# A change to a kernel

A Trainium2 kernel in raw Bass. Each change is traced through the code before it is run; then its result is given, and at the end why.

## The inputs

From the reference program:

~~~python
kernel_name = 'mk_seq_postln_d1_jaxref_r8_bf76f9'
_drawn_inputs = setup_inputs
def setup_inputs(seed: int=0):
    np.random.seed(seed)
    _w = jnp.asarray
    def _L0_attn_setup():
        import jax, jax.numpy as jnp
        import numpy as np
        DIM = 128
        HEADS = 16
        HEAD_DIM = DIM // HEADS
        FEAT = 32
        B, N = (4, 512)
        def _elu1(x):
            return jnp.where(x > 0, x + 1.0, jnp.exp(x))
        key = jax.random.key(seed)
        k_x, k_qkv, k_proj, k_wo, k_bo = jax.random.split(key, 5)
        x = jax.random.normal(k_x, (B, N, DIM), dtype=jnp.float32)
        w_qkv = jax.random.normal(k_qkv, (DIM, 3 * DIM), dtype=jnp.float32) * (1.0 / np.sqrt(DIM))
        proj_matrix = jax.random.normal(k_proj, (HEADS, HEAD_DIM, FEAT), dtype=jnp.float32) * (1.0 / np.sqrt(HEAD_DIM))
        w_out = jax.random.normal(k_wo, (DIM, DIM), dtype=jnp.float32) * (1.0 / np.sqrt(DIM))
        b_out = jax.random.normal(k_bo, (DIM,), dtype=jnp.float32) * 0.01
        return {'x': x, 'w_qkv': w_qkv, 'proj_matrix': proj_matrix, 'w_out': w_out, 'b_out': b_out}
    _L0_attn_in = _L0_attn_setup()
    def _L0_ffn_setup():
        import jax, jax.numpy as jnp
        import numpy as np
        EPS = 1e-12
        def _l2norm(v):
            n = jnp.sqrt(jnp.sum(v * v, axis=-1, keepdims=True))
            return v / jnp.maximum(n, EPS)
        key = jax.random.key(seed)
        ks = jax.random.split(key, 6)
        B, S, D, F, E = (2, 256, 128, 512, 8)
        std = 0.02
        return {'x': jax.random.normal(ks[0], (B, S, D), jnp.float32), 'Wp': jax.random.normal(ks[1], (D, D), jnp.float32) * (1.0 / np.sqrt(D)), 'sim_matrix': jax.random.normal(ks[2], (E, D), jnp.float32) * std, 'temperature': jnp.asarray(1.0, jnp.float32), 'W1': jax.random.normal(ks[3], (E, D, F), jnp.float32) * (1.0 / np.sqrt(D)), 'b1': jnp.zeros((E, F), jnp.float32), 'W2': jax.random.normal(ks[4], (E, F, D), jnp.float32) * (1.0 / np.sqrt(F)), 'b2': jnp.zeros((E, D), jnp.float32)}
    _L0_ffn_in = _L0_ffn_setup()
    _d = {'L0_attn_x': _L0_attn_in['x'], 'L0_attn_w_qkv': _L0_attn_in['w_qkv'], 'L0_attn_proj_matrix': _L0_attn_in['proj_matrix'], 'L0_attn_w_out': _L0_attn_in['w_out'], 'L0_attn_b_out': _L0_attn_in['b_out'], 'L0_ffn_Wp': _L0_ffn_in['Wp'], 'L0_ffn_sim_matrix': _L0_ffn_in['sim_matrix'], 'L0_ffn_temperature': _L0_ffn_in['temperature'], 'L0_ffn_W1': _L0_ffn_in['W1'], 'L0_ffn_b1': _L0_ffn_in['b1'], 'L0_ffn_W2': _L0_ffn_in['W2'], 'L0_ffn_b2': _L0_ffn_in['b2']}
    _x0 = _d['L0_attn_x']
    _d['L0_attn_x'] = jax.random.normal(jax.random.fold_in(jax.random.key(seed), 1), (8, 512, 128), dtype=_x0.dtype)
    del _x0
    return _d
def setup_inputs(seed=0):
    import zlib
    import numpy as np
    out = dict(_drawn_inputs(seed))
    spreads = {'L0_ffn_b1': (0.0, 0.1), 'L0_ffn_b2': (0.0, 0.1)}
    factors = {}
    for name, (base, spread) in spreads.items():
        noise = np.random.default_rng([zlib.crc32(name.encode()), seed]).standard_normal(out[name].shape)
        drawn = base * np.exp(spread * noise) if base else spread * noise
        out[name] = jnp.asarray(drawn.astype(out[name].dtype))
    for name, factor in factors.items():
        out[name] = (out[name] * factor).astype(out[name].dtype)
    return out
~~~

## The kernel

This version passes the check below. Parts that the changes do not touch are left out, as marked.

~~~python
from contextlib import ExitStack
import concourse.bass as bass
from concourse import mybir
F32 = mybir.dt.float32
F32R = mybir.dt.float32r
BF16 = mybir.dt.bfloat16
U32 = mybir.dt.uint32
I32 = mybir.dt.int32
ALU = mybir.AluOpType
ACT = mybir.ActivationFunctionType
AX = mybir.AxisListType
def build_layer(nc, x, w_qkv, proj_matrix, w_out, b_out, wp, sim, temperature, w1, b1, w2, b2, out, comb_dram):
    SEQS, N, D = x.shape
    HEADS, HD, FEAT = proj_matrix.shape
    E, _, F = w1.shape
    P = 128
    T = N // P
    NF = HEADS * FEAT
    FC = NF // P
    HC = HEADS // FC
    VW = HD + 1
    KC = HC * VW
    CH = F // P
    GW = D + E
# ... lines 25 to 31 left out
    EARLY = 4
    N1 = -(-(2 * N * EARLY - E * (P - 1)) // P)
    N2 = NT - N1
    SEGS = SEQS * E
    BIG = 1.0e9
    MAGIC = 12582912.0
    HALF_UP = 127.0 / 128 - 63.5 / 128
    HALF_DOWN = -63.5 / 128
    CW = F + CH
    BW = CW + D
    XR = 16
    YR = 12
    LOOK = 4
    WR = 3
    XB = 4
# ... lines 47 to 56 stand in the diff
    C_AT = {0: 47, 1: 51, 2: 55, 3: 59, 4: 63, 5: 67, 6: 71}
    C_AGGR, C_SHIFT, C_ROWS, C_STORE = 6, 9, 10, 13
    with ExitStack() as ctx:
        def sb(name, shape, dt=F32):
            return ctx.enter_context(nc.sbuf_tensor(name, shape, dt))
        def sem(name):
            return ctx.enter_context(nc.semaphore(name))
        xs_dram = nc.dram_tensor("routed_rows", (E * CAP, XW), F32, kind="Internal").ap()
        y_dram = nc.dram_tensor("expert_rows", (PAIRS, D), F32, kind="Internal").ap()
        ident = sb("ident", [P, P])
        tri, ones_b = sb("tri", [P, P], BF16), sb("ones_b", [P, P], BF16)
        iota8 = sb("iota8", [P, T, 2, E])
        iota_i = sb("iota_i", [P, T, 2, E], I32)
        head_mask = sb("head_mask", [P, HEADS])
        kv_mask = sb("kv_mask", [P, HC])
# ... lines 72 to 94 left out
        gate_w = sb("gate_w", [P, GW])
# ... lines 96 to 106 left out
        q_feat = sb("q_feat", [P, FC, N])
        kv_t = sb("kv_t", [P, 2, HC, FEAT])
        kv_bd = sb("kv_bd", [P, FC, HC, VW])
# ... lines 110 to 112 left out
        attnT = sb("attnT", [P, N])
# ... lines 114 to 118 left out
        x2T = sb("x2T", [P, N])
# ... lines 120 to 127 left out
        member = sb("member", [P, T + 1, E], BF16)
        pos0 = sb("pos0", [P, SEQS + 1, E])
        pos = sb("pos", [P, T, E])
# ... lines 131 to 167 left out
        pair = [ctx.enter_context(nc.psum_tensor(f"pair{i}", [P, 2, N], F32)) for i in range(2)]
        B = [pair[0][:, 0, :], pair[0][:, 1, :], pair[1][:, 0, :], pair[1][:, 1, :]]
        B += [ctx.enter_context(nc.psum_tensor(f"bank{i}", [P, N], F32))[:, :] for i in range(4, 8)]
        s_in_qkv, s_in_wo, s_in_gate, s_in_bias, s_in_w2 = (
            sem("s_in_" + n) for n in ("qkv", "wo", "gate", "bias", "w2"))
        s_in_w1 = sem("s_in_w1")
        s_const = sem("s_const")
        s_dest = sem("s_dest")
# ... lines 176 to 181 left out
        s_gfold, s_gw = sem("s_gfold"), sem("s_gw")
        s_x_in = [sem(f"s_x_in{i}") for i in range(XB)]
        s_xT, s_xT_sb, s_xT_hi, s_xT_lo = sem("s_xT"), sem("s_xT_sb"), sem("s_xT_hi"), sem("s_xT_lo")
        s_v, s_v_sb = sem("s_v"), sem("s_v_sb")
# ... lines 186 to 190 left out
        s_x2T, s_x2T_sb = sem("s_x2T"), sem("s_x2T_sb")
        s_gate, s_sq, s_nc, s_in_norm = sem("s_gate"), sem("s_sq"), sem("s_nc"), sem("s_in_norm")
        s_scores, s_best, s_gap, s_tanh = sem("s_scores"), sem("s_best"), sem("s_gap"), sem("s_tanh")
        s_route, s_member, s_rank = sem("s_route"), sem("s_member"), sem("s_rank")
        s_pos, s_slots = sem("s_pos"), sem("s_slots")
        s_sc0, s_sc1, s_bump = sem("s_sc0"), sem("s_sc1"), sem("s_bump")
        s_list1, s_tab1 = sem("s_list1"), sem("s_tab1")
        s_list2, s_tab2, s_pad_row = sem("s_list2"), sem("s_tab2"), sem("s_pad_row")
        s_pads = sem("s_pads")
        s_xt = [sem(f"s_xt{i}") for i in range(XR)]
        s_tT, s_tT_sb = sem("s_tT"), sem("s_tT_sb")
        s_up, s_w1_t, s_gelu = sem("s_up"), sem("s_w1_t"), sem("s_gelu")
        s_down, s_y = sem("s_down"), sem("s_y")
        s_ysc = [sem(f"s_ysc{i}") for i in range(YR)]
        s_yb = [sem("s_yb0"), sem("s_yb1")]
        s_yb_last = [sem(f"s_yb_last{t}") for t in range(T)]
        s_z0, s_z, s_st2 = sem("s_z0"), sem("s_z"), sem("s_st2")
        s_ln2, s_rs2, s_nm2, s_norm = sem("s_ln2"), sem("s_rs2"), sem("s_nm2"), sem("s_norm")
        s_out = [sem(f"s_out{i}") for i in range(ZR)]
        x_view = x.rearrange("s (p t) d -> s p t d", t=T)
        out_view = out.rearrange("s (p t) d -> s p t d", t=T)
# ... lines 212 to 219 stand in the diff
        def listed(i):
            return (tab1, i) if i < N1 else (tab2, i - N1)
        def wait_listed(eng, i):
            if i == 0:
                eng.wait_ge(s_tab1, 1)
            if i == N1:
                eng.wait_ge(s_tab2, 1)
        block = ctx.enter_context(nc.Block())
        @block.sync
        def _(sp):
            def load_x(s):
                wait_if(sp, s_ln1, 4 * (s - XB) + 1)
                sp.dma_start(x_tok[:, s % XB, :, :], x_view[s]).then_inc(s_x_in[s % XB], 16)
            def load_tile(i):
# ... lines 234 to 307 left out
        def _(pool):
# ... lines 309 to 370 left out
            nc.gpsimd.memset(tri[:, :], 1.0).then_inc(s_dest, 1)
            nc.gpsimd.memset(ones_b[:, :], 1.0).then_inc(s_dest, 1)
            nc.gpsimd.memset(member[:, T, :], 0.0).then_inc(s_dest, 1)
# ... lines 374 to 384 left out
            nc.gpsimd.affine_select(out=tri[:, :], in_=tri[:, :], compare_op=ALU.is_gt, fill=0.0, base=0,
                                    pattern=[[1, P]], channel_multiplier=-1).then_inc(s_dest, 1)
            nc.gpsimd.tensor_copy(part_f[:, :], part_i[:, :]).then_inc(s_dest, 1)
            nc.gpsimd.tensor_copy(pos0[:, 0, :], e_cap[:, :]).then_inc(s_dest, 1)
# ... lines 389 to 428 left out
        def _(pe):
# ... lines 430 to 433 left out
            def transpose_x(s):
                pe.wait_ge(s_x_in[s % XB], 16 * (s // XB) + 16)
                for t in range(T):
                    mm = nc.tensor.transpose(B[4][:, cols(t)], x_tok[:, s % XB, t, :], ident[:, :])
                mm.then_inc(s_xT, 1)
            def values(s):
                pe.wait_ge(s_xT_sb, s + 1)
                for t in range(T):
                    mm = nc.tensor.matmul(B[4][:, cols(t)], xT[:, s % 2, cols(t)], wqkv_raw[:, 2 * D:3 * D],
                                          start=True, stop=True)
                mm.then_inc(s_v, 1)
            def keys(s, i, j):
# ... lines 446 to 449 left out
                t = cols(2 * i + j)
                mm = three(pair[1 - i][:, j, :], xT_hi[:, s % 2, t], xT_lo[:, s % 2, t], wk_hi[:, :], wk_lo[:, :])
                if j == 1:
                    mm.then_inc(s_pre, 1)
            def queries(s, i, j):
                if j == 0:
                    pe.wait_ge(s_relu, 4 * s + i + 1)
                c = cols(2 * i + j)
                mm = three(pair[1 - i][:, j, :], wq_hi[:, c], wq_lo[:, c], xT_hi[:, s % 2, :], xT_lo[:, s % 2, :])
                if j == 1:
                    mm.then_inc(s_pre, 1)
            def sum_keys_values(s, i):
                if i == 0:
                    pe.wait_ge(s_feat, 4 * s + 2)
                    pe.wait_ge(s_v_sb, s + 1)
                at = slice(i * P, i * P + P)
                for t in range(T):
                    for c in range(FC):
                        rows = slice(c * HC * HD, (c + 1) * HC * HD)
                        w = v_sb[:, t, rows] if i == 0 else ones_f[:, :]
                        mm = nc.tensor.matmul(B[5][rows, at], w, k_feat[:, t, cols(c)], start=(t == 0),
                                              stop=(t == T - 1), tile_position=(0, c * HC * HD))
                if i == 1:
                    mm.then_inc(s_kv, 1)
            def transpose_sums(s):
                pe.wait_ge(s_kv_t, s + 1)
                pe.wait_ge(s_relu, 4 * s + 3)
                for i in range(2):
                    mm = nc.tensor.transpose(B[3][:, cols(i)], kv_t[:, i, :, :].rearrange("p h f -> p (h f)"),
                                             ident[:, :])
                mm.then_inc(s_kv_ps, 1)
            def numerators(s, t):
# ... lines 482 to 492 stand in the diff
            def transpose_attn(s):
                pe.wait_ge(s_attn, 2 * s + 2)
                for t in range(T):
                    mm = nc.tensor.transpose(B[6][:, cols(t)], attn[:, t, :, :].rearrange("p h i -> p (h i)"),
                                             ident[:, :])
                mm.then_inc(s_aT, 1)
# ... lines 499 to 508 stand in the diff
                for t in range(T):
                    mm = nc.tensor.matmul(B[7][:, cols(t)], attnT[:, cols(t)], wo[:, :], start=False, stop=(t == T - 1))
# ... lines 511 to 516 stand in the diff
            def gate(s, half):
                if half == 0:
# ... lines 519 to 526 stand in the diff
                                          start=True, stop=True)
                if half == 1:
# ... lines 529 to 540 stand in the diff
            def keep_warm(n, bank):
                for _ in range(n):
                    nc.tensor.transpose(bank[:, 0:P], ident[:, :], ident[:, :])
            pe.wait_ge(s_const, 10)
            keep_warm(4, B[0])
            pe.wait_ge(s_in_qkv, 32)
            for i in range(2):
                mm = nc.tensor.transpose(B[6][:, cols(i)], wqkv_raw[:, cols(i)], ident[:, :])
            mm.then_inc(s_wqkT_ps, 1)
            transpose_x(0)
            pe.wait_ge(s_wqkT, 1)
            pe.wait_ge(s_proj_bd, 1)
            for i in (1, 0):
                nc.tensor.matmul(B[7 if i else 5], wqkT[:, i, :], proj_bd[:, :, :].rearrange("p h f -> p (h f)"),
                                 start=True, stop=True).then_inc(s_fold, 1)
# ... lines 556 to 564 left out
            nc.tensor.matmul(B[6][:, P:P + E], sim_n[:, :], ident[0:E, 0:E], start=True, stop=True)
            nc.tensor.matmul(B[6][:, P + E:P + E + E * CH], b1_rows[:, :], ident[0:E * CH, 0:E * CH],
                             start=True, stop=True).then_inc(s_cols_ps, 1)
            pe.wait_ge(s_fold_lo, 2)
            for j in range(2):
                queries(0, 0, j)
            pe.wait_ge(s_v_sb, 1)
            transpose_x(1)
            queries(0, 1, 0)
            sum_keys_values(0, 0)
            queries(0, 1, 1)
            sum_keys_values(0, 1)
            pe.wait_ge(s_cols, 1)
            nc.tensor.matmul(B[7][:, 0:E], wp_raw[:, :], simT[:, :], start=True, stop=True).then_inc(s_gfold, 1)
            for s in range(1, SEQS):
# ... lines 580 to 611 stand in the diff
                nc.tensor.transpose(B[2][:, 0:P], xt[:, i % XR, 0:D], ident[:, :]).then_inc(s_tT, 1)
            def up(i):
                pe.wait_ge(s_w1_t, i + 1)
                pe.wait_ge(s_tT_sb, i + 1)
                wait_if(pe, s_gelu, i - 1)
                for c in range(CH):
                    mm = nc.tensor.matmul(B[i % 2][:, cols(c)], w1_t[:, i % WR, cols(c)], xtT[:, i % 2, :],
                                          start=True, stop=True)
                mm.then_inc(s_up, 1)
            def down(i):
                wait_listed(pe, i)
                tab, j = listed(i)
                offset = pe.value_load(tab[j:j + 1, 0:1], min_val=0, max_val=(E - 1) * F)
                pe.wait_ge(s_gelu, i + 1)
                wait_if(pe, s_y, i - 1)
                if i == 0:
                    pe.wait_ge(s_in_w2, 16)
                if i == 0:
                    pe.wait_ge(s_kv_bd, SEQS)
                if i == 1:
                    pe.wait_ge(s_attn, 2 * SEQS)
                for c in range(CH):
                    rows = w2_sb[:, c * D:]
                    mm = nc.tensor.matmul(B[3 + i % 2][:, 0:D], h[:, i % 2, cols(c)], rows[:, bass.ds(offset, D)],
                                          start=(c == 0), stop=(c == CH - 1))
# ... lines 637 to 656 stand in the diff
                    gate(SEQS - 1, 0)
                    gate(SEQS - 1, 1)
                if at == "rank7":
                    rank(SEQS - 1)
                if i < NT:
                    transpose_tile(i)
                if 0 <= i - 1 < NT:
                    up(i - 1)
                if 0 <= i - 2 < NT:
                    down(i - 2)
        @block.scalar
        def _(act):
            def load_table(function):
                nc.scalar.activation(table_probe[:, :], minus_half[:, 0:1], function)
            def take_x(s):
# ... lines 672 to 676 left out
            def exps(s, i):
                act.wait_ge(s_pre, 4 * s + i + 1)
                wait_if(act, s_feat, 4 * s + i - 1)
                src = pair[1 - i % 2][:, :, :].rearrange("p j n -> p (j n)")
                nc.scalar.activation(expo[:, i % 2, :], src, ACT.Exp)
                nc.scalar.activation(relu[:, i % 2, :], src, ACT.Relu).then_inc(s_relu, 1)
            def take_sums(s):
                act.wait_ge(s_kv_ps, s + 1)
                wait_if(act, s_num, 2 * s)
                sums = B[3][:, 0:2 * P].rearrange("p (k c j i) -> p k c j i", k=2, c=FC, j=HC)
                nc.scalar.activation(kv_bd[:, :, :, 0:HD], sums[:, 0, :, :, :], ACT.Copy)
                nc.scalar.activation(kv_bd[:, :, :, HD], sums[:, 1, :, :, 0], ACT.Copy).then_inc(s_kv_bd, 1)
            def attention_T(s):
                act.wait_ge(s_aT, s + 1)
                wait_if(act, s_mix, s)
                nc.scalar.activation(attnT[:, :], B[6], ACT.Copy).then_inc(s_attnT, 1)
            def take_x2(s):
                act.wait_ge(s_x2T, s + 1)
                wait_if(act, s_gate, s)
                nc.scalar.activation(x2T[:, :], B[6], ACT.Copy).then_inc(s_x2T_sb, 1)
            def square_norms(s):
                act.wait_ge(s_gate, s + 1)
                wait_if(act, s_nc, s)
                for t in range(T):
                    at = t % 2 * GW
                    ins = nc.scalar.activation(squares[:, t, :], B[7 if t < 2 else 5][:, at:at + D], ACT.Square,
# ... lines 703 to 714 left out
            nc.scalar.activation(wk_hi[:, :], B[7], ACT.Copy).then_inc(s_fold_hi, 1)
            act.wait_ge(s_fold, 2)
            nc.scalar.activation(wq_hi[:, :], B[5], ACT.Copy).then_inc(s_fold_hi, 1)
            exps(0, 0)
            exps(0, 1)
            act.wait_ge(s_cols_ps, 1)
            nc.scalar.activation(simT[:, :], B[6][:, P:P + E], ACT.Copy).then_inc(s_cols, 1)
            nc.scalar.activation(w1_sb[:, :, F:CW], B[6][:, P + E:P + E + E * CH].rearrange("p (e c) -> p e c", e=E),
                                 ACT.Copy).then_inc(s_b1_cols, 1)
            nc.scalar.activation(gate_w[:, 0:D], B[6][:, 0:D], ACT.Copy).then_inc(s_gw, 1)
            exps(0, 2)
            take_x(1)
            exps(0, 3)
            act.wait_ge(s_gfold, 1)
# ... lines 729 to 740 stand in the diff
                attention_T(r)
                exps(s, 2)
                if s + 1 < SEQS:
# ... lines 744 to 751 stand in the diff
                for c in range(CH):
                    ins = nc.scalar.activation(h[:, i % 2, cols(c)], B[i % 2][:, cols(c)], ACT.Gelu,
                                               bias=w1_t[:, i % WR, F + c:F + c + 1])
                ins.then_inc(s_gelu, 1)
            def last_rows(s, i):
                if i == 0:
                    act.wait_ge(s_nm2, s + 1)
                for t in (2 * i, 2 * i + 1):
                    ins = nc.scalar.activation(z[:, s % ZR, t, :], z[:, s % ZR, t, :], ACT.Identity,
                                               scale=rs2[:, s % 2, t:t + 1], bias=nm2[:, s % 2, t:t + 1])
# ... lines 762 to 770 stand in the diff
                if at == "x2T":
                    take_x2(SEQS - 1)
                if at == "squares7":
                    square_norms(SEQS - 1)
                if at == "tanh7":
                    gap_to_tanh(SEQS - 1)
                if 0 <= i - 1 < NT:
                    gelu(i - 1)
                for s in range(SEQS - 1):
                    if C_ROWS <= i - C_AT[s] < C_ROWS + 2:
                        last_rows(s, i - C_AT[s] - C_ROWS)
            for i in range(2):
                act.wait_ge(s_nm2, SEQS + i)
                last_rows(SEQS - 1, i)
        @block.vector
        def _(dve):
# ... lines 787 to 791 left out
            def take_values(s):
                dve.wait_ge(s_v, s + 1)
                wait_if(dve, s_kv, s)
                nc.vector.tensor_copy(v_sb[:, :, :].rearrange("p t d -> p (t d)"), B[4]).then_inc(s_v_sb, 1)
            def features(s, i):
                dve.wait_ge(s_relu, 4 * s + i + 1)
                if i < 2:
                    wait_if(dve, s_kv, s)
                    dst = k_feat[:, 2 * i:2 * i + 2, :]
                else:
                    wait_if(dve, s_num, s)
                    dst = q_feat[:, 2 * i - 4:2 * i - 2, :]
                nc.vector.scalar_tensor_tensor(
                    out=dst.rearrange("p j n -> p (j n)"), in0=expo[:, i % 2, :], scalar=1.0, in1=relu[:, i % 2, :],
                    op0=ALU.min, op1=ALU.add).then_inc(s_feat, 1)
            def mask_key_values(s):
                dve.wait_ge(s_kv, s + 1)
                wait_if(dve, s_kv_ps, s)
                nc.vector.tensor_tensor(kv_t[:, :, :, :],
                                        B[5][:, 0:2 * P].rearrange("p (k j f) -> p k j f", k=2, j=HC),
                                        kv_mask[:, :].unsqueeze(1).unsqueeze(3).broadcast_to([P, 2, HC, FEAT]),
                                        ALU.mult).then_inc(s_kv_t, 1)
# ... lines 814 to 820 stand in the diff
                dve.wait_ge(s_den, 4 * s + 2 * i + 1)
                nc.vector.reciprocal(inv_den[:, ts, :].rearrange("p t h -> p (t h)"),
                                     den[:, ts, :].rearrange("p t h -> p (t h)")).then_inc(s_den, 1)
                dve.wait_ge(s_den, 4 * s + 2 * i + 2)
                wait_if(dve, s_aT, s)
                nc.vector.tensor_tensor(
                    attn[:, ts, :, :].rearrange("p t h i -> p (t h) i"), v[:, :, 0:HD],
                    inv_den[:, ts, :].rearrange("p t h -> p (t h)").unsqueeze(2).broadcast_to([P, G, HD]), ALU.mult)\
                    .then_inc(s_attn, 1)
            def row_statistics(rows, stats, moments, biased, semaphore, base):
                for t in range(T):
                    ins = nc.vector.bn_stats(stats[:, t, :], rows(t))
                ins.then_inc(semaphore, 1)
                dve.wait_ge(semaphore, base + 1)
# ... lines 835 to 838 left out
                nc.vector.tensor_scalar(biased[:, :], moments[:, :, 1], LN_EPS, None, ALU.add).then_inc(semaphore, 1)
            def sum_and_statistics(s):
                dve.wait_ge(s_mix, s + 1)
                nc.vector.tensor_tensor(s1[:, :, :].rearrange("p t d -> p (t d)"), B[7],
                                        x_tok[:, s % XB, :, :].rearrange("p t d -> p (t d)"), ALU.add).then_inc(s_ln1, 1)
                dve.wait_ge(s_ln1, 4 * s + 1)
                row_statistics(lambda t: s1[:, t, :], st1, mv1, ve1, s_ln1, 4 * s + 1)
# ... lines 846 to 851 left out
            def guard_norms(s):
                dve.wait_ge(s_sq, s + 1)
                nc.vector.tensor_scalar(norm_c[:, :], norm_sq[:, :], NORM_EPS ** 2, None, ALU.max).then_inc(s_nc, 1)
            def top_two(s):
                dve.wait_ge(s_in_norm, s + 1)
                for i in range(2):
                    ins = nc.vector.tensor_tensor(
                        scores[:, 2 * i:2 * i + 2, :],
                        B[7 if i == 0 else 5][:, 0:2 * GW].rearrange("p (t g) -> p t g", g=GW)[:, :, D:GW],
                        inv_norm[:, 2 * i:2 * i + 2].unsqueeze(2).broadcast_to([P, 2, E]), ALU.mult)
                ins.then_inc(s_scores, 1)
                dve.wait_ge(s_scores, s + 1)
                for t in range(T):
                    ins = nc.vector.max(best[:, t, :], scores[:, t, :])
                ins.then_inc(s_best, 1)
                dve.wait_ge(s_best, s + 1)
                nc.vector.tensor_tensor(gap[:, :], best[:, :, 0], best[:, :, 1], ALU.subtract).then_inc(s_gap, 1)
                for t in range(T):
                    ins = nc.vector.max_index(best_i[:, t, :], best[:, t, :], scores[:, t, :])
                ins.then_inc(s_route, 1)
                dve.wait_ge(s_route, 2 * s + 1)
                nc.vector.tensor_tensor(chosen[:, :, :, :], iota8[:, :, :, :],
                                        best_i[:, :, 0:2].unsqueeze(3).broadcast_to([P, T, 2, E]), ALU.is_equal)\
                    .then_inc(s_route, 1)
                dve.wait_ge(s_route, 2 * s + 2)
                nc.vector.tensor_tensor(member[:, 0:T, :], chosen[:, :, 0, :], chosen[:, :, 1, :], ALU.add)\
                    .then_inc(s_member, 1)
            def weigh(s):
                dve.wait_ge(s_tanh, s + 1)
                nc.vector.tensor_scalar(probs[:, s, :, 0], gap_tanh[:, :], 0.5, 0.5, ALU.mult, ALU.add)
                nc.vector.tensor_scalar(probs[:, s, :, 1], gap_tanh[:, :], -0.5, 0.5, ALU.mult, ALU.add)
            def place(s):
# ... lines 884 to 892 stand in the diff
                                        pos[:, :, :].unsqueeze(2).broadcast_to([P, T, 2, E]), ALU.mult)\
                    .then_inc(s_pos, 1)
                dve.wait_ge(s_pos, 4 * s + 3)
                nc.vector.tensor_reduce(pos[:, :, 0:2], pick[:, :, :, :], AX.X, ALU.add).then_inc(s_pos, 1)
                dve.wait_ge(s_pos, 4 * s + 4)
                nc.vector.tensor_copy(slot_of[:, s, :, :], pos[:, :, 0:2]).then_inc(s_slots, 1)
            def first_list():
                dve.wait_ge(s_pos, 4 * (EARLY - 1) + 2)
                nc.vector.tensor_tensor(nf_a[:, :], pos0[:, EARLY, :], e_cap[:, :], ALU.subtract).then_inc(s_list1, 1)
                dve.wait_ge(s_list1, 1)
                nc.vector.tensor_scalar(nf_b[:, :], nf_a[:, :], 1.0 / P, HALF_DOWN, ALU.mult, ALU.add)\
                    .then_inc(s_list1, 1)
                dve.wait_ge(s_list1, 2)
                nc.vector.tensor_scalar(nf_a[:, :], nf_b[:, :], MAGIC, None, ALU.add).then_inc(s_list1, 1)
# ... lines 907 to 909 left out
                nc.vector.tensor_tensor_scan(c1[:, 1:E + 1], seg_one[:, 0:E], full[:, :], 0.0, ALU.mult, ALU.add)\
# ... lines 911 to 913 left out
                nc.vector.scalar_tensor_tensor(out=base1[:, :], in0=c1[:, 0:E], scalar=-float(P), in1=e_cap[:, :],
                                               op0=ALU.mult, op1=ALU.add).then_inc(s_list1, 1)
                nc.vector.tensor_scalar(nf_b[:, :], c1[:, 0:E], -1.0, float(N1), ALU.mult, ALU.add).then_inc(s_list1, 1)
# ... lines 917 to 924 left out
                nc.vector.tensor_reduce(sum1[:, :], val1[:, :, :], AX.X, ALU.add).then_inc(s_list1, 1)
# ... lines 926 to 928 left out
                nc.vector.scalar_tensor_tensor(out=tab1[:, 2:3], in0=part_f[:, :], scalar=float(P), in1=sum1[:, 1:2],
                                               op0=ALU.mult, op1=ALU.add).then_inc(s_list1, 1)
                dve.wait_ge(s_list1, 16)
                nc.vector.tensor_copy(tab1[:, 3:4], part_f[:, :]).then_inc(s_tab1, 1)
            def second_list(part):
                if part == 0:
                    nc.vector.tensor_tensor(cnt[:, :, :], pos0[:, :, :],
                                            e_cap[:, :].unsqueeze(1).broadcast_to([P, SEQS + 1, E]), ALU.subtract)\
                        .then_inc(s_list2, 1)
                    nc.vector.tensor_copy(pad_row[:, :], pos0[:, SEQS, :]).then_inc(s_pad_row, 1)
                    dve.wait_ge(s_list2, 1)
                    nc.vector.tensor_scalar(nt_a[:, :, :], cnt[:, :, :], 1.0 / P, HALF_UP, ALU.mult, ALU.add)\
                        .then_inc(s_list2, 1)
                if part == 1:
                    dve.wait_ge(s_list2, 2)
                    nc.vector.tensor_scalar(cnt[:, :, :], nt_a[:, :, :], MAGIC, None, ALU.add).then_inc(s_list2, 1)
# ... lines 945 to 949 left out
                if part == 2:
# ... lines 951 to 954 left out
                    nc.vector.tensor_tensor_scan(c2[:, 1:SEGS + 1], seg_one[:, :], seg[:, :], 0.0, ALU.mult, ALU.add)\
# ... lines 956 to 961 left out
                if part == 4:
                    dve.wait_ge(s_list2, 8)
                    nc.vector.scalar_tensor_tensor(
                        out=base2[:, 0:SEGS].rearrange("p (s e) -> p s e", e=E),
                        in0=rel2[:, :].rearrange("p (s e) -> p s e", e=E), scalar=float(P),
                        in1=e_cap[:, :].unsqueeze(1).broadcast_to([P, SEQS, E]), op0=ALU.mult, op1=ALU.add)\
                        .then_inc(s_list2, 1)
                    nc.vector.scalar_tensor_tensor(out=base2[:, SEGS:SEGS + 1], in0=part_f[:, :], scalar=-float(P),
                                                   in1=pos0[:, SEQS, E - 1:E], op0=ALU.mult, op1=ALU.add)\
# ... lines 971 to 973 left out
                if part == 5:
# ... lines 975 to 980 left out
                    nc.vector.tensor_reduce(sum2[:, :], val2[:, :, :], AX.X, ALU.add).then_inc(s_list2, 1)
                if part == 6:
# ... lines 983 to 985 left out
                    nc.vector.scalar_tensor_tensor(out=tab2[:, 2:3], in0=part_f[:, :], scalar=float(P), in1=sum2[:, 1:2],
                                                   op0=ALU.mult, op1=ALU.add).then_inc(s_list2, 1)
# ... lines 988 to 994 left out
            nc.vector.tensor_reduce(kv_mask[:, :], head_mask[:, :].rearrange("p (c j) -> p j c", c=FC), AX.X, ALU.add)\
# ... lines 996 to 1000 left out
            nc.vector.tensor_reduce(sim_s[:, 3:4], sim_sq[:, :], AX.X, ALU.add).then_inc(s_sim, 1)
# ... lines 1002 to 1006 left out
            take_values(0)
            dve.wait_ge(s_fold_hi, 2)
            nc.vector.tensor_tensor(wq_lo[:, :], B[5], wq_hi[:, :].bitcast(F32), ALU.subtract).then_inc(s_fold_lo, 1)
            dve.wait_ge(s_sim, 4)
            dve.wait_ge(s_sim_root, 1)
            nc.vector.tensor_scalar(sim_n[:, :], sim_raw[:, :], sim_s[:, 2:3], inv_temp[:, :], ALU.mult, ALU.mult)\
                .then_inc(s_sim, 1)
            features(0, 0)
            features(0, 1)
            features(0, 2)
            x_low(1)
            features(0, 3)
            dve.wait_ge(s_kv_mask, 1)
            mask_key_values(0)
# ... lines 1021 to 1044 stand in the diff
            def take_tile(i):
                dve.wait_ge(s_tT, i + 1)
                wait_if(dve, s_up, i - 1)
                nc.vector.tensor_copy(xtT[:, i % 2, :], B[2][:, 0:P]).then_inc(s_tT_sb, 1)
            def take_w1(i):
                wait_listed(dve, i)
                tab, j = listed(i)
                shift[i] = dve.value_load(tab[j:j + 1, 1:2], min_val=0, max_val=(E - 1) * BW)
                if i == 0:
                    dve.wait_ge(s_in_w1, 16)
                    dve.wait_ge(s_b1_cols, 1)
                wait_if(dve, s_gelu, i - WR + 1)
                nc.vector.tensor_copy(w1_t[:, i % WR, :], w1_flat[:, bass.ds(shift[i], CW)]).then_inc(s_w1_t, 1)
            def take_y(i):
                dve.wait_ge(s_down, i + 1)
# ... lines 1060 to 1064 left out
                nc.vector.tensor_tensor(y_sb[:, i % YR, :], B[3 + i % 2][:, 0:D], flat[:, bass.ds(shift[i], D)], ALU.add)\
                    .then_inc(s_y, 1)
                del shift[i]
            def weigh_first(s, t):
# ... lines 1069 to 1074 left out
                nc.vector.scalar_tensor_tensor(
                    out=z[:, s % ZR, t, :], in0=yb[:, s % 2, t, 0, :], scalar=probs[:, s, t, 0:1],
                    in1=x2[:, s * T + t, 0:D], op0=ALU.mult, op1=ALU.add).then_inc(s_z0, 1)
            def weigh_second(s, t):
                dve.wait_ge(s_z0, T * s + t + 1)
                nc.vector.scalar_tensor_tensor(
                    out=z[:, s % ZR, t, :], in0=yb[:, s % 2, t, 1, :], scalar=probs[:, s, t, 1:2],
                    in1=z[:, s % ZR, t, :], op0=ALU.mult, op1=ALU.add).then_inc(s_z, 1)
# ... lines 1083 to 1085 left out
            def last_moments(s):
# ... lines 1087 to 1092 left out
                nc.vector.tensor_scalar(ve2[:, s % 2, :], mv2[:, s % 2, :, 1], LN_EPS, None, ALU.add).then_inc(s_ln2, 1)
            def shift_rows(s):
                dve.wait_ge(s_rs2, s + 1)
                nc.vector.scalar_tensor_tensor(out=nm2[:, s % 2, :], in0=mv2[:, s % 2, :, 0], scalar=-1.0, in1=rs2[:, s % 2, :],
                                               op0=ALU.mult, op1=ALU.mult).then_inc(s_nm2, 1)
            def blend(s, k):
                if 0 <= k < T:
                    weigh_first(s, k)
                if 0 <= k - 1 < T:
                    weigh_second(s, k - 1)
                if 0 <= k - 2 < T:
                    last_stats(s, k - 2)
                if k == C_AGGR:
                    last_moments(s)
                if k == C_SHIFT:
# ... lines 1108 to 1122 stand in the diff
                if at == "guard7":
                    guard_norms(SEQS - 1)
                if at == "top7":
                    top_two(SEQS - 1)
                if at == "place7":
                    place(SEQS - 1)
                if i in LIST_AT:
                    second_list(LIST_AT.index(i))
                if at == "weigh7":
                    weigh(SEQS - 1)
                if 0 <= i - 3 < NT:
                    take_y(i - 3)
                if i < NT:
                    take_tile(i)
                    take_w1(i)
                for s in range(SEQS - 1):
                    blend(s, i - C_AT[s])
            def last_half(i):
# ... lines 1141 to 1147 left out
                nc.vector.tensor_scalar(ve2[:, s % 2, ts], mv2[:, s % 2, ts, 1], LN_EPS, None, ALU.add)\
# ... lines 1149 to 1195 left out
~~~

## The check

Each version is built for the chip and then run in the instruction-level simulator with its race detector on. The run must end, and the outputs must be finite and agree with the reference within bounds. A version can fail by a data race, a semaphore race, a deadlock, NaN or inf, wrong values, a read of memory that it has not written, or a refusal by the build. The simulator fills memory that was never written with NaN and refuses most reads of bytes that still belong to an earlier tile.

## Change 1, to the kernel above

~~~diff
--- before.py
+++ after.py
@@ -47,10 +47,10 @@
     ZR = 4
     def last_tile(s):
         return min(2 * N // P * (max(s, EARLY - 1) + 1) + E - 1, NT - 1)
-    PE_TAIL = {0: "gate6_num", 1: "num", 2: "attnT", 3: "rank6_mix", 6: "x2T", 7: "gate7", 10: "rank7"}
-    ACT_TAIL = {1: "squares6", 2: "attnT", 4: "tanh6", 6: "x2T", 7: "squares7", 10: "tanh7"}
-    DVE_TAIL = {1: "guard6_heads", 2: "heads_top6", 3: "route6_stats", 5: "rows", 8: "guard7", 9: "top7", 10: "place7",
-                18: "weigh7"}
+    PE_TAIL = {0: "x2T6_num", 1: "gate6_num", 2: "attnT", 3: "mix", 4: "rank6", 6: "x2T", 7: "gate7", 10: "rank7"}
+    ACT_TAIL = {2: "squares6_attnT", 4: "tanh6", 6: "x2T", 7: "squares7", 10: "tanh7"}
+    DVE_TAIL = {1: "heads", 2: "heads_guard6", 3: "top6", 4: "stats_place6", 5: "rows", 8: "guard7", 9: "top7",
+                10: "place7", 18: "weigh7"}
     LIST_AT = (11, 12, 13, 14, 15, 16, 17)
     PADS_AT = 15
     Y_EARLY = 5
@@ -212,8 +212,7 @@
         y_view = y_dram.rearrange("(s p t k) d -> s p t k d", p=P, t=T, k=2)
         def cols(t):
             return slice(t * P, (t + 1) * P)
-        def rank_bank(s):
-            return B[7] if s < SEQS - 2 else B[5]
+        counts = B[6][:, 0:(T + 1) * E]
         def wait_if(eng, semaphore, value):
             if value > 0:
                 eng.wait_ge(semaphore, value)
@@ -482,11 +481,13 @@
                 if t == 0:
                     pe.wait_ge(s_feat, 4 * s + 4)
                     pe.wait_ge(s_kv_bd, s + 1)
-                if t == 2 and s + 1 < SEQS:
-                    pe.wait_ge(s_v_sb, s + 2)
+                    if s + 1 < SEQS:
+                        pe.wait_ge(s_v_sb, s + 2)
+                if t == 2:
+                    wait_if(pe, s_x2T_sb, s)
                 for c in range(FC):
                     at = (t % 2 * FC + c) * KC
-                    mm = nc.tensor.matmul(B[6 if t < 2 else 4][:, at:at + KC], q_feat[:, c, cols(t)],
+                    mm = nc.tensor.matmul(B[4 if t < 2 else 6][:, at:at + KC], q_feat[:, c, cols(t)],
                                           kv_bd[:, c, :, :], start=True, stop=True)
                 if t % 2 == 1:
                     mm.then_inc(s_num, 1)
@@ -499,10 +500,7 @@
             def mix_heads(s):
                 if s == 0:
                     pe.wait_ge(s_in_wo, 32)
-                if s < SEQS - 1:
-                    wait_if(pe, s_pos, 4 * (s - 1) + 2)
-                else:
-                    pe.wait_ge(s_scores, s)
+                wait_if(pe, s_scores, s)
                 nc.tensor.matmul(B[7], ones_row[:, :], bo[:, :].unsqueeze(1).broadcast_to([1, T, D]),
                                  start=True, stop=False)
                 pe.wait_ge(s_attnT, s + 1)
@@ -511,6 +509,7 @@
                 mm.then_inc(s_mix, 1)
             def transpose_x2(s):
                 pe.wait_ge(s_x2, s + 1)
+                wait_if(pe, s_pos, 4 * (s - 1) + 2)
                 for t in range(T):
                     mm = nc.tensor.transpose(B[6][:, cols(t)], x2[:, s * T + t, 0:D], ident[:, :])
                 mm.then_inc(s_x2T, 1)
@@ -519,8 +518,6 @@
                     pe.wait_ge(s_x2T_sb, s + 1)
                 else:
                     pe.wait_ge(s_kv_t, min(s + 2, SEQS))
-                    if s == SEQS - 1:
-                        pe.wait_ge(s_pos, 4 * (s - 1) + 2)
                 for t in (2 * half, 2 * half + 1):
                     at = t % 2 * GW
                     mm = nc.tensor.matmul(B[7 if t < 2 else 5][:, at:at + GW], x2T[:, cols(t)], gate_w[:, :],
@@ -529,12 +526,14 @@
                     mm.then_inc(s_gate, 1)
             def rank(s):
                 pe.wait_ge(s_member, s + 1)
+                if s == SEQS - 1:
+                    pe.wait_ge(s_x2T_sb, SEQS)
                 pe.wait_ge(s_dest, 15)
                 W = (T + 1) * E
-                nc.tensor.matmul(rank_bank(s)[:, 0:W], tri[:, :], member[:, :, :].rearrange("p t e -> p (t e)"),
+                nc.tensor.matmul(counts, tri[:, :], member[:, :, :].rearrange("p t e -> p (t e)"),
                                  start=True, stop=False)
                 for t in range(T):
-                    mm = nc.tensor.matmul(rank_bank(s)[:, (t + 1) * E:W], ones_b[:, :],
+                    mm = nc.tensor.matmul(counts[:, (t + 1) * E:W], ones_b[:, :],
                                           member[:, t:t + 1, :].broadcast_to([P, T - t, E]),
                                           start=False, stop=(t == T - 1))
                 mm.then_inc(s_rank, 1)
@@ -580,32 +579,33 @@
                 r, q = s - 1, s - 2
                 values(s)
                 transpose_sums(r)
-                if s == 1:
-                    pe.wait_ge(s_gw, 2)
-                if q >= 0:
-                    gate(q, 0)
-                    gate(q, 1)
                 keys(s, 0, 0)
+                if q >= 0:
+                    transpose_x2(q)
                 numerators(r, 0)
                 keys(s, 0, 1)
                 numerators(r, 1)
+                if s == 1:
+                    pe.wait_ge(s_gw, 2)
+                if q >= 0:
+                    gate(q, 0)
+                    gate(q, 1)
                 keys(s, 1, 0)
                 numerators(r, 2)
                 keys(s, 1, 1)
                 numerators(r, 3)
-                if q >= 0:
-                    rank(q)
                 queries(s, 0, 0)
                 queries(s, 0, 1)
                 transpose_attn(r)
                 mix_heads(r)
+                if q >= 0:
+                    rank(q)
                 if s + 1 < SEQS:
                     transpose_x(s + 1)
                 queries(s, 1, 0)
                 sum_keys_values(s, 0)
                 queries(s, 1, 1)
                 sum_keys_values(s, 1)
-                transpose_x2(r)
             def transpose_tile(i):
                 pe.wait_ge(s_xt[i % XR], 16 * (i // XR) + 16)
                 wait_if(pe, s_tT_sb, i)
@@ -637,20 +637,22 @@
                 mm.then_inc(s_down, 1)
             for i in range(NT + 2):
                 at = PE_TAIL.get(i)
+                if at == "x2T6_num":
+                    transpose_sums(SEQS - 1)
+                    transpose_x2(SEQS - 2)
+                    numerators(SEQS - 1, 0)
+                    numerators(SEQS - 1, 1)
                 if at == "gate6_num":
-                    transpose_sums(SEQS - 1)
                     gate(SEQS - 2, 0)
                     gate(SEQS - 2, 1)
-                    numerators(SEQS - 1, 0)
-                    numerators(SEQS - 1, 1)
-                if at == "num":
                     numerators(SEQS - 1, 2)
                     numerators(SEQS - 1, 3)
                 if at == "attnT":
                     transpose_attn(SEQS - 1)
-                if at == "rank6_mix":
+                if at == "mix":
+                    mix_heads(SEQS - 1)
+                if at == "rank6":
                     rank(SEQS - 2)
-                    mix_heads(SEQS - 1)
                 if at == "x2T":
                     transpose_x2(SEQS - 1)
                 if at == "gate7":
@@ -729,12 +731,12 @@
             nc.scalar.activation(gate_w[:, D:GW], B[7][:, 0:E], ACT.Copy).then_inc(s_gw, 1)
             for s in range(1, SEQS):
                 r, q = s - 1, s - 2
+                take_sums(r)
                 if q >= 0:
                     take_x2(q)
-                take_sums(r)
+                exps(s, 0)
                 if q >= 0:
                     square_norms(q)
-                exps(s, 0)
                 exps(s, 1)
                 if q >= 0:
                     gap_to_tanh(q)
@@ -744,8 +746,8 @@
                     take_x(s + 1)
                 exps(s, 3)
             load_table(ACT.Gelu)
+            take_sums(SEQS - 1)
             take_x2(SEQS - 2)
-            take_sums(SEQS - 1)
             def gelu(i):
                 act.wait_ge(s_up, i + 1)
                 wait_if(act, s_down, i - 1)
@@ -762,9 +764,8 @@
                 ins.then_inc(s_norm, 1)
             for i in range(NT + 14):
                 at = ACT_TAIL.get(i)
-                if at == "squares6":
+                if at == "squares6_attnT":
                     square_norms(SEQS - 2)
-                if at == "attnT":
                     attention_T(SEQS - 1)
                 if at == "tanh6":
                     gap_to_tanh(SEQS - 2)
@@ -814,7 +815,7 @@
             def normalize_heads(s, i):
                 G = 2 * HEADS
                 ts = slice(2 * i, 2 * i + 2)
-                v = B[6 if i == 0 else 4][:, 0:G * VW].rearrange("p (g i) -> p g i", i=VW)
+                v = B[4 if i == 0 else 6][:, 0:G * VW].rearrange("p (g i) -> p g i", i=VW)
                 dve.wait_ge(s_num, 2 * s + i + 1)
                 nc.vector.tensor_scalar(den[:, ts, :].rearrange("p t h -> p (t h)"), v[:, :, HD], DEN_EPS, None, ALU.add)\
                     .then_inc(s_den, 1)
@@ -884,9 +885,9 @@
                 dve.wait_ge(s_rank, s + 1)
                 if s == 0:
                     dve.wait_ge(s_dest, 18)
-                nc.vector.tensor_tensor(pos[:, :, :], rank_bank(s)[:, 0:T * E].rearrange("p (t e) -> p t e", e=E),
+                nc.vector.tensor_tensor(pos[:, :, :], counts[:, 0:T * E].rearrange("p (t e) -> p t e", e=E),
                                         pos0[:, s:s + 1, :].broadcast_to([P, T, E]), ALU.add).then_inc(s_pos, 1)
-                nc.vector.tensor_tensor(pos0[:, s + 1, :], rank_bank(s)[:, T * E:(T + 1) * E], pos0[:, s, :], ALU.add)\
+                nc.vector.tensor_tensor(pos0[:, s + 1, :], counts[:, T * E:(T + 1) * E], pos0[:, s, :], ALU.add)\
                     .then_inc(s_pos, 1)
                 dve.wait_ge(s_pos, 4 * s + 2)
                 nc.vector.tensor_tensor(pick[:, :, :, :], chosen[:, :, :, :],
@@ -1021,24 +1022,25 @@
             for s in range(1, SEQS):
                 r, q = s - 1, s - 2
                 take_values(s)
-                if q >= 0:
-                    guard_norms(q)
-                    top_two(q)
                 normalize_heads(r, 0)
                 features(s, 0)
+                if q >= 0:
+                    guard_norms(q)
                 normalize_heads(r, 1)
                 if q >= 0:
+                    top_two(q)
+                features(s, 1)
+                sum_and_statistics(r)
+                if q >= 0:
                     place(q)
-                features(s, 1)
-                if q >= 0:
-                    weigh(q)
-                sum_and_statistics(r)
                 features(s, 2)
                 if s + 1 < SEQS:
                     x_low(s + 1)
+                if q >= 0:
+                    weigh(q)
+                mask_key_values(s)
                 norm_rows(r)
                 features(s, 3)
-                mask_key_values(s)
                 if q == EARLY - 1:
                     first_list()
             shift = {}
@@ -1108,15 +1110,16 @@
                     shift_rows(s)
             for i in range(NT + 14):
                 at = DVE_TAIL.get(i)
-                if at == "guard6_heads":
+                if at == "heads":
+                    normalize_heads(SEQS - 1, 0)
+                if at == "heads_guard6":
                     guard_norms(SEQS - 2)
-                    normalize_heads(SEQS - 1, 0)
-                if at == "heads_top6":
                     normalize_heads(SEQS - 1, 1)
+                if at == "top6":
                     top_two(SEQS - 2)
-                if at == "route6_stats":
+                if at == "stats_place6":
+                    sum_and_statistics(SEQS - 1)
                     place(SEQS - 2)
-                    sum_and_statistics(SEQS - 1)
                 if at == "rows":
                     norm_rows(SEQS - 1)
                     weigh(SEQS - 2)
~~~

### Trace

1. Hunks in order.
 - The tail tables regroup the sequence-6 and sequence-7 work.
 - `rank_bank` (B[7]/B[5]) becomes `counts`, 40 columns of B[6].
 - `numerators` swaps banks: t 0,1 to B[4], t 2,3 to B[6]. The `s_v_sb` wait moves to t=0 and an `s_x2T_sb` wait appears at t=2.
 - `mix_heads` waits on `s_scores`.
 - `transpose_x2` gains an `s_pos` wait, and `gate` loses one.
 - `rank` gains `s_x2T_sb` for the last sequence.
 - The PE, ACT and DVE loop bodies and tails are reordered. `normalize_heads` swaps banks and `place` reads `counts`.

2. Names. Every new table string has a branch: PE `x2T6_num`, `gate6_num`, `attnT`, `mix`, `rank6`; ACT `squares6_attnT`; DVE `heads`, `heads_guard6`, `top6`, `stats_place6`. The later strings keep theirs. `counts` is 5*8=40 fp32, 160 bytes of a 2 KiB bank. The numerators need 32*9=288 columns. Both fit.

3. B[6] in a middle trip, s=3 (r=2, q=1), in PE order: x2 transpose(1), numerators(2,2..3), attn transpose(2), rank(1). Is each write behind the previous reader?
 - `transpose_x2(1)` waits `s_pos` 4*0+2=2. That is the second increment of `place(0)`, carried by the last instruction that reads `counts`. Attention(1) was read before `s_attnT` 2, which `mix_heads(1)` awaited on PE one trip earlier.
 - `numerators(2,2)` waits `s_x2T_sb` 2, which `take_x2(1)` gives.
 - `transpose_attn(2)` waits `s_attn` 6, after `normalize_heads(2,1)` has read B[6].
 - `rank(1)` follows `mix_heads(2)`, which waited `s_attnT` 3.
 The chain closes with no two engines in the bank, which is what the Trainium skill's PSUM page demands per bank and quadrant.

4. B[6] at the ends.
 - s=1: `numerators(0,2)` has no x2T wait, and B[6] still holds the transposed `wp_raw`, sim and b1 columns. ACT copies these before its second `s_gw` increment. `pe.wait_ge(s_gw, 2)` now stands after `numerators(r, 1)` but still ahead of `numerators(r, 2)`, and only the latter touches B[6].
 - Tail: `transpose_x2(6)` waits `s_pos` 22 (place 5); `numerators(7,2)` waits `s_x2T_sb` 7; `transpose_attn(7)` waits `s_attn` 16. `mix_heads(7)` at i=3 waits `s_attnT` 8 before rank(6) at i=4. `transpose_x2(7)` waits `s_pos` 26, and rank(7) waits `s_x2T_sb` 8. Each matches the reader it needs.

5. B[4]. `numerators(r,0)` overwrites values(s), whose reader is `take_values(s)`. The wait `s_v_sb` s+1 now stands at t=0 (parameter r, so r+2=s+1).
 For r=7 that wait is skipped; does anything else cover it? `sum_keys_values(7,0)` already waited `s_v_sb` 8 on PE.
 The next writer, `transpose_x(s+1)`, comes after `transpose_attn(r)` and its `s_attn` 2r+2, which covers the first half now read there. In the tail, down(1) writes B[4] behind `s_attn` 16. Covered.

6. B[7] and B[5]. `mix_heads(r)` waits `s_scores` r = q+1, raised after both score reads of `top_two(q)`. The squares are earlier still, since `guard_norms` waits `s_sq` and `top_two` waits `s_in_norm`.
 `sum_keys_values(s)` has no such wait on B[5]. Could it overwrite gate half 1? It follows `mix_heads(r)` on PE, so the scores wait protects it too.
 `gate(q,0)` writes B[7] after `s_x2T_sb` q+1, which follows `s_x2` and so the DVE read of the mix. `gate(q,1)` waits `s_kv_t` q+2, after the B[5] read by `mask_key_values(r)`. With rank gone from these banks, the removed `s_pos` wait in `gate` guarded nothing that remains there.

7. B[3]. `keys(s,0,1)` overwrites the transposed sums that `take_sums(r)` reads. `numerators(r,0)` sits before it and waits `s_kv_bd` r+1. `keys(s,0,0)` touches B[2] only, last read by exps(r,2), and `transpose_sums` waited `s_relu` 4r+3.

8. Deadlock in a middle trip.
 - PE `transpose_x2(q)` needs `norm_rows(q)`, from the previous DVE trip. ACT does take_sums, take_x2, exps 0; PE supplies kv_ps, x2T, then pre 4s+1 in that order.
 - PE gate needs take_x2, which precedes it. ACT `square_norms(q)` feeds DVE `guard_norms(q)`, placed after features(s,0), which needs only exps 0.
 - PE numerators 2,3 do not depend on guard. `normalize_heads(r,1)` then gives `s_attn`; `top_two(q)` gives scores, gap and member.
 - ACT runs gap_to_tanh(q), then `attention_T(r)`, whose aT needs only `s_attn`. PE mix(r) then has scores and attnT.
 - DVE `sum_and_statistics(r)` needs mix, and `place(q)` needs rank(q), issued in that same order on PE.
 Each wait points to an earlier item.

9. DVE end of trip. `mask_key_values(s)` now precedes `norm_rows(r)` and features(s,3). It needs `s_kv` s+1, whose PE source needs `s_feat` 4s+2 and `s_relu` 4s+2, both earlier. `weigh(q)` needs tanh, which ACT issues before attention_T. `x_low(s+1)` needs take_x(s+1), after PE's `transpose_x(s+1)`, itself after rank(q), whose member comes from the earlier `top_two(q)`. No circle.
 The Pool body is left out; printed DVE order changes for it only in that the statistics of r precede place(q), and `norm_rows(r)` still follows both.

10. Tail cycles.
 - DVE i=1 `heads` needs `s_num` 15 from PE i=0. DVE i=2 guard6 needs ACT i=2 squares6, first in that branch, which needs gate(6) at PE i=1. ACT's gelu(0) before it needs up(0), also PE i=1.
 - PE i=2 attn transpose needs DVE i=2. ACT `attention_T(7)` follows squares6, so guard6 is not held by it.
 - DVE i=3 top6 feeds PE i=3 mix. DVE i=4 takes mix(7), then rank(6) from the top of PE i=4; PE i=3's up(2) and down(1) need DVE i=2 and ACT i=2 work.
 - x2(8) at DVE i=5 serves PE i=6.
 All forward.

11. SBUF reuse under the new order.
 - `features(s,2)` waits `s_relu` 4s+3 and `s_num` s, and overwrites q_feat read by all numerators of r. DVE's earlier `normalize_heads(r,1)` waited `s_num` 2r+2, so reads are finished.
 - `member` is rewritten by `top_two(q+1)` only after `place(q)` waited `s_rank`. `gap` and `gap_tanh` are separated by `weigh(q)` waiting `s_tanh` and by `s_gap`.
 - `x2T` is guarded by `s_gate` q and `kv_bd` by `s_num` 2r.

12. Weighing. No race, stale read or cycle follows from the printed lines. The riskiest new access is the rank counts sharing B[6] with x2 transposes, closed by `wait_if(pe, s_pos, 4 * (s - 1) + 2)`. The remaining doubt is the left-out Pool order. The forecast is a pass.

Verdict before the run: it passes the check (chance of passing: 88 in 100).

### Result

The version passed the check.

## Why change 1 passed

A near version failed with a data race:

~~~text
PsumBankConflict: PSUM bank conflict (core 0): DVE READ(bank5) and the earlier PE WRITE(bank5) both use PSUM bank 5, partitions 0-31, and nothing orders them: the earlier instruction is PE instruction #266 and engine DVE is only synchronized with PE instructions through #239.
Prior Instruction I-2322 :  PE Matmult out=[dt.float32@bank5_set+128:[[512, 32], [1, 128]]] in=[dt.float32@k_feat_set:[[2048, 128], [1, 128]], dt.float32@ones_f_set:[[32, 128], [1, 32]]] start_tensor_calc=True stop_tensor_calc=False tile_size=(128, 32) tile_position=(0, 0) 
[cut]
~~~

From that version to this one:

~~~diff
--- before.py
+++ after.py
@@ -213,5 +213,5 @@
         def cols(t):
             return slice(t * P, (t + 1) * P)
-        counts = B[5][:, 2 * GW:2 * GW + (T + 1) * E]
+        counts = B[6][:, 0:(T + 1) * E]
         def wait_if(eng, semaphore, value):
             if value > 0:
@@ -510,4 +510,5 @@
             def transpose_x2(s):
                 pe.wait_ge(s_x2, s + 1)
+                wait_if(pe, s_pos, 4 * (s - 1) + 2)
                 for t in range(T):
                     mm = nc.tensor.transpose(B[6][:, cols(t)], x2[:, s * T + t, 0:D], ident[:, :])
@@ -526,4 +527,6 @@
             def rank(s):
                 pe.wait_ge(s_member, s + 1)
+                if s == SEQS - 1:
+                    pe.wait_ge(s_x2T_sb, SEQS)
                 pe.wait_ge(s_dest, 15)
                 W = (T + 1) * E
@@ -594,8 +597,8 @@
                 queries(s, 0, 0)
                 queries(s, 0, 1)
-                if q >= 0:
-                    rank(q)
                 transpose_attn(r)
                 mix_heads(r)
+                if q >= 0:
+                    rank(q)
                 if s + 1 < SEQS:
                     transpose_x(s + 1)
~~~

The easiest break was the shared home of the rank counts. `counts = B[6][:, 0:(T + 1) * E]` puts them in the bank of the x2 and attention transposes and half the numerators.

Three orders hold it. `rank(q)` follows `mix_heads(r)`, which waited `s_attnT` r+1, so ACT has read the attention. The next writer, `transpose_x2(q+1)`, has `wait_if(pe, s_pos, 4 * (s - 1) + 2)`, that is 4q+2, raised by the second DVE read of `counts` in `place(q)`. `rank` of the last sequence waits `s_x2T_sb` SEQS.

The near version kept the counts in B[5], columns 272 to 311. Its message names a PE write from `k_feat` with `ones_f` at +128, which is `sum_keys_values(s, 1)`. The message does not name the DVE read, but among the printed reads of bank 5 only the count read of `place(q)` fits: the score reads of `top_two(q)` come before `features(s, 1)`, for which the sums wait, and `mask_key_values(s)` waits for the sums. `mix_heads` waits `s_scores`, which covers the score reads but not the later count read, so nothing held the sums back from bank 5. Columns 0 to 255 and 272 to 311 are disjoint, yet share the bank. The rule is in the message, and the Trainium skill's PSUM page states it too: engines must be kept apart by bank and quadrant, not by address. In B[6] the sums never meet the counts.

On a chip. No chip run of this version is shown, and a pass in the simulator leaves that open.

The trace in hindsight. The forecast was right. Step 3 decided it, with step 4 for the tail. Recounted: `s_pos` 2, 22 and 26, `s_attn` 6 and 16, `s_x2T_sb` 2, 7 and 8 all match the lines. Step 6 gave the scores wait as the cover for B[5]; that suffices because the counts left that bank, the point the near version's message shows. Steps 8, 9 and 11 lean partly on left-out bodies (`gap_to_tanh`, `take_x`, `x_low`, `norm_rows`), and step 9 left the Pool order open. The pass settles these doubts for the simulator check only.

To carry over. When a change moves a small result into a PSUM bank that other work uses, list every access to that whole bank, earlier and later, reads included, and wherever the engines differ find the wait that orders it with the result's write and with its last read, even where the columns are disjoint.
